# A change to a kernel

A Trainium2 kernel in Tile. Each change is traced through the code before it is run; then its result is given, and at the end why.

## The inputs

From the reference program:

~~~python
kernel_name = 'mk_gnn_resnorm_d1_gnn_r8_36cd62'
_drawn_inputs = setup_inputs
def setup_inputs(seed: int=0):
    np.random.seed(seed)
    _w = jnp.asarray
    def _rec_inputs():
        import jax
        import jax.numpy as jnp
        _gk = jax.random.key(seed)
        x = -0.000202 + 1 * jax.random.normal(jax.random.fold_in(_gk, 1), (12500, 128), jnp.float32)
        _s = jax.random.randint(jax.random.fold_in(_gk, 2), (100000,), 0, 12500, jnp.int32)
        _d = jax.random.randint(jax.random.fold_in(_gk, 3), (100000,), 0, 12500, jnp.int32)
        _loop = jnp.arange(12500, dtype=jnp.int32)
        src = jnp.concatenate([_s, _d, _loop])
        dst = jnp.concatenate([_d, _s, _loop])
        _o = jnp.argsort(dst, stable=True)
        src = src[_o]
        dst = dst[_o]
        edge_attr_128 = -4.21973e-05 + 0.999841 * jax.random.normal(jax.random.fold_in(_gk, 11), (212500, 128), jnp.float32)
        return (x, src, dst, edge_attr_128)
    x, src, dst, edge_attr_128 = _rec_inputs()
    def _L0_gnn_setup():
        import jax, jax.numpy as jnp
        import numpy as np
        NUM_HEADS = 8
        BN_EPS = 1e-05
        ATTN_EPS = 1e-06
        key = jax.random.key(seed)
        N, E, D = (6250, 75000, 128)
        ks = jax.random.split(key, 7)
        s = 1.0 / np.sqrt(D).astype(np.float32)
        return {'x': jax.random.normal(ks[0], (N, D), jnp.float32), 'edge_attr': jax.random.normal(ks[1], (E, D), jnp.float32), 'WQ': jax.random.normal(ks[2], (D, D), jnp.float32) * s, 'WK': jax.random.normal(ks[3], (D, D), jnp.float32) * s, 'WV': jax.random.normal(ks[4], (D, D), jnp.float32) * s, 'WE': jax.random.normal(ks[5], (D, D), jnp.float32) * s, 'bn_gamma': jnp.ones((D,), jnp.float32), 'bn_beta': jnp.zeros((D,), jnp.float32), 'edge_index': jax.random.randint(ks[6], (2, E), 0, N, dtype=jnp.int32)}
    _L0_gnn_all = _L0_gnn_setup()
    _L0_gnn_in = {k: v for k, v in _L0_gnn_all.items() if k in ('WQ', 'WK', 'WV', 'WE', 'bn_gamma', 'bn_beta')}
    del _L0_gnn_all
    return {'x': x, 'src': src, 'dst': dst, 'edge_attr_128': edge_attr_128, 'L0_gnn_WQ': _L0_gnn_in['WQ'], 'L0_gnn_WK': _L0_gnn_in['WK'], 'L0_gnn_WV': _L0_gnn_in['WV'], 'L0_gnn_WE': _L0_gnn_in['WE'], 'L0_gnn_bn_gamma': _L0_gnn_in['bn_gamma'], 'L0_gnn_bn_beta': _L0_gnn_in['bn_beta']}
def setup_inputs(seed=0):
    import zlib
    import numpy as np
    out = dict(_drawn_inputs(seed))
    spreads = {'L0_gnn_bn_gamma': (1.0, 0.2), 'L0_gnn_bn_beta': (0.0, 0.1)}
    factors = {}
    for name, (base, spread) in spreads.items():
        noise = np.random.default_rng([zlib.crc32(name.encode()), seed]).standard_normal(out[name].shape)
        drawn = base * np.exp(spread * noise) if base else spread * noise
        out[name] = jnp.asarray(drawn.astype(out[name].dtype))
    for name, factor in factors.items():
        out[name] = (out[name] * factor).astype(out[name].dtype)
    return out
~~~

## The kernel

This version passes the check below. Parts that the changes do not touch are left out, as marked.

~~~python
from contextlib import ExitStack
import concourse.bass as bass
import concourse.tile as tile
from concourse import mybir
from concourse.bass import ds
from concourse._compat import with_exitstack
F32 = mybir.dt.float32
BF16 = mybir.dt.bfloat16
U8 = mybir.dt.uint8
I32 = mybir.dt.int32
AF = mybir.ActivationFunctionType
OP = mybir.AluOpType
AX = mybir.AxisListType
ET = mybir.EngineType
P = 128
# ... lines 16 to 46 stand in the diff
    assert n > 1 and len(sizes) % 2 == 0
    starts = [sum(sizes[:g]) for g in range(len(sizes))]
    cuts = list(range(0, N - 64, CH)) + [N - 64, N]
    due = {}
    at = [t * N // T for t in starts]
    low = [max(0, a - MARGIN) for a in at]
    high = [min(N, a + MARGIN) for a in at]
    for j, c in enumerate(cuts[1:]):
        need = (c + (64 if c < N - CH else 24)) * T
        g = next((g for g, t in enumerate(starts) if t * N >= need), None)
        if g is not None:
            due.setdefault(g, []).append(j)
            low[g] = max(low[g], c)
    shift = [a // RING * RING - PAD + RING * wraps(a, b) for a, b in zip(low, high)]
    return sizes, starts, cuts, due, [float(a) for a in low + high + shift]
def wraps(low, high):
    return high + WN > (low // RING + 1) * RING
def col_plan(sizes):
    full = sizes.count(U) // 2
    groups, end = [], P
    while FIRST_COL + -(-end // COLS) - 1 + COL_LAG < full:
        groups.append(max(NX, FIRST_COL + -(-end // COLS) - 1 + COL_LAG))
        end += P
    assert sorted(set(groups)) == groups
    return groups
def row_plan(sizes):
    full, used = sizes.count(U) // 2, set(col_plan(sizes))
    groups, end = [], P
    while True:
        g = FIRST_ROW + -(-end // SP_ROWS) + ROW_LAG
        while g in used:
# ... lines 78 to 81 left out
        groups.append(g)
        end += P
def v_plan(sizes):
    full, used = sizes.count(U) // 2, set(col_plan(sizes) + row_plan(sizes))
    tiles, at, end = [], [], P
    while True:
        m = FIRST_COL + -(-end // V_COLS)
        while (m - FIRST_COL) * COLS % P < COLS:
            m += 1
        g = m + COL_LAG - 1
        while g in used:
            g += 1
        if g >= full:
            return tiles, at
        used.add(g)
        tiles.append(g)
        at.append(m)
        end += P
def row_groups(sizes):
    return [2 * g for g in col_plan(sizes) + row_plan(sizes) + v_plan(sizes)[0]]
@with_exitstack
def gnn_kernel(
# ... lines 104 to 111 left out
    eaT: bass.AP,
# ... lines 113 to 121 left out
):
    nc = tc.nc
    N, D = out.shape
    T = src.shape[1]
    NW = dstb.shape[1]
    usizes, ustarts, cuts, due, bounds = plan(N, T)
    NG = NW // 2
    sizes = [usizes[2 * g] + usizes[2 * g + 1] for g in range(NG)]
    starts = [ustarts[2 * g] for g in range(NG)]
    NCH = len(cuts) - 1
    assert D == P and NW == len(usizes)
    ctx.enter_context(tc.manual_schedule())
    consts = ctx.enter_context(tc.tile_pool(name="consts", bufs=1))
# ... lines 135 to 140 stand in the diff
    tps = ExitStack()
    tab = tps.enter_context(tc.tile_pool(name="table", bufs=1))
    late = []
    kvd = dram.tile([N, 2 * P], F32, name="kvd")
    full = usizes.count(U) // 2
    hT = dram.tile([P, N], F32, name="hT")
# ... lines 147 to 158 stand in the diff
        n = min(SEC, T - s * SEC)
        t = wp.tile([P, SEC], I32, name=names, bufs=2)
        if s:
            nc.sync.dma_start(t[:, :n], of[:, s * SEC:s * SEC + n])
        return t
    def load_section(s):
        SRC[s] = section("srcs", s, src)
        REL[s] = section("rel", s, dst)
    def part(secs, e, n):
        a = e % SEC
        assert a + n <= SEC
        return secs[e // SEC][:, a:a + n]
    load_section(0)
    nc.scalar.dma_start(SRC[0][:, :nxg * G], src[:, :nxg * G])
# ... lines 173 to 177 left out
    def load_xT(upto):
        while loaded[0] < min(upto, N):
# ... lines 180 to 186 left out
    w_e = consts.tile([P, P], F32, name="w_e")
    gb = consts.tile([P, 2], F32, name="gb")
    def load_rest():
# ... lines 190 to 192 left out
        nc.scalar.dma_start(w_e, we)
        nc.scalar.dma_start(SRC[0][:, nxg * G:], src[:, nxg * G:SEC])
# ... lines 195 to 201 left out
    def xt_tile():
        if late:
            return late[0].tile([P, 4, P], F32, name="xtl", bufs=1)
        return tab.tile([P, 4, P], F32, name="xt", bufs=2)
    io_i = xt_tile().bitcast(I32)[:, 0, :]
# ... lines 207 to 209 left out
    nc.vector.tensor_copy(iota_ps, io_i)
# ... lines 211 to 213 left out
    nc.vector.tensor_scalar(ident, iota_ps, piota, None, op0=OP.is_equal)
# ... lines 215 to 223 left out
    nc.vector.memset(hx[:, N:], 0.0)
    stats = consts.tile([P, NCH, 6], F32, name="stats")
    KV, XG, SLOT, PAIR = {}, {}, {}, {}
    free = list(range(NSLOT))
    pending = list(range(nxg, NG))
    table = [False]
# ... lines 230 to 238 stand in the diff
        KV[g] = lambda a, b, c, n=P: v[:, a:b, c:c + n]
    def gather(out, table, e):
        return nc.gpsimd.indirect_dma_start(out=out, out_offset=None, in_=table,
                                            in_offset=bass.IndirectOffsetOnAxis(ap=part(SRC, e, 1), axis=0))
    queued = []
    BY = {}
    def by(key, step):
        BY[key] = step
        return step
    def issue(n=0):
        while len(queued) > n:
            f, *a = queued.pop(0)
            f(*a)
    def pace(step):
        if queued:
            f, *a = queued.pop(0)
            tc.add_manual_dep(f(*a).ins, step.ins.name,
                              mybir.DependencyInfo(mybir.DependencyClass.Sync, mybir.DependencyReason.DATA),
# ... lines 257 to 263 stand in the diff
    assert tot_rows % (2 * SP_ROWS) == 0 and row_tiles == sorted(row_tiles)
    v_tiles, v_at = v_plan(usizes)
    tot_v = len(v_tiles) * P
    apart = set(col_tiles + row_tiles + v_tiles)
    v_ids = consts.tile([P, 2 * V_COLS], I32, name="v_ids")
    nc.vector.memset(v_ids, 0)
    XV = {}
    row_ids = consts.tile([P, 2 * SP_ROWS], I32, name="row_ids")
# ... lines 272 to 274 left out
    BY_ROW = {}
    XC = {}
    nc.vector.memset(col_ids, 0)
    def load_ids(to, n, first, total):
        m, rest = divmod(total, n)
        for p, k, w in ((0, m, n), (m, 1, rest)):
            if w and k:
                nc.sync.dma_start(to[p:p + k, :w], bass.AP(
                    tensor=rsrc.tensor, offset=rsrc.offset + first + n * p, ap=[[n, k], [1, w]]))
    def load_col_ids():
        load_ids(col_ids, 2 * COLS, 0, tot)
        load_ids(row_ids, 2 * SP_ROWS, tot, tot_rows)
        load_ids(v_ids, 2 * V_COLS, tot + tot_rows, tot_v)
    OFFV = {}
    def load_v(g):
        q = g - FIRST_COL
        if 0 <= q < -(-tot_v // V_COLS):
            at = q % 2 * V_COLS
            _, OFFV[g] = nc.values_load_multi_w_load_instructions(
                v_ids[q // 2:q // 2 + 1, at:at + V_COLS], engines=(ET.DVE,), min_val=0, max_val=N - 1,
                skip_runtime_bounds_check_because="node ids")
    def fetch_v(g):
        for r, off in zip(range((g - FIRST_COL) * V_COLS, tot_v), OFFV.get(g, ())):
            k = r // P
            if r % P == 0:
                XV[k] = wp.tile([P, P], F32, name="xv", bufs=2)
            nc.vector.tensor_copy(XV[k][:, r % P:r % P + 1], hx[:, ds(off, 1)])
    OFFS = {}
    def load_cols(g, half):
        q = g - FIRST_COL
        if 0 <= q < -(-tot // COLS):
            at = q % 2 * COLS + half * LOAD
            _, offs = nc.values_load_multi_w_load_instructions(
                col_ids[q // 2:q // 2 + 1, at:at + LOAD], engines=(ET.Activation,), min_val=0, max_val=N - 1,
                skip_runtime_bounds_check_because="node ids")
            OFFS[g, half] = offs
    def fetch_cols(g, half):
        first = (g - FIRST_COL) * COLS + half * LOAD
        for r, off in zip(range(first, tot), OFFS.get((g, half), ())):
            k = col_tiles[r // P]
            if r % P == 0:
                XC[k] = late[0].tile([P, P], F32, name="xc", bufs=2)
            nc.scalar.activation(XC[k][:, r % P:r % P + 1], hx[:, ds(off, 1)], AF.Copy)
    def col_tile(g):
        q = (g - FIRST_COL) * COLS
        return col_tiles[q // P - 1] if 0 < q // P <= len(col_tiles) and q % P < COLS else None
    def fetch_rows(g):
        q = g - FIRST_ROW
        if not 0 <= q < tot_rows // SP_ROWS:
            return
        c = q % 2 * SP_ROWS
        _, offs = nc.values_load_multi_w_load_instructions(
            row_ids[q // 2:q // 2 + 1, c:c + SP_ROWS], engines=(ET.SP,), min_val=0,
            max_val=(N - 1) * 8 * P, skip_runtime_bounds_check_because="node ids")
        for r, off in enumerate(offs, q * SP_ROWS):
# ... lines 330 to 336 left out
    def rows_out(g):
        k = (g - FIRST_ROW - ROW_LAG + 1) * SP_ROWS // P - 1
        if 0 <= k < len(row_tiles) and g == FIRST_ROW + -(-P * (k + 1) // SP_ROWS) - 1 + ROW_LAG:
            w = nc.scalar.wait_ge(rows_in[k % NSEM], 16 * P * (k // NSEM + 1))
            tc.declare_fence(w.ins, group=f"rows{k}")
            step = nc.scalar.activation(KV[row_tiles[k]](G - 1, G, 0, 2 * P)[:, 0, :], BY_ROW[k], AF.Copy)
            tc.declare_no_dep(step.ins, group=f"rows{k}", reason="the semaphore of the rows")
    PAIRS = {}
# ... lines 345 to 351 stand in the diff
            k = col_tile(g) if col_tile(g) is not None else v_tiles[v_at.index(g)]
            nc.scalar.activation(KV[k](G - 1, G, 0, 2 * P)[:, 0, :], PAIRS[g], AF.Copy)
    def load_kv():
        while free and pending and table[0]:
            g = pending.pop(0)
            i = free.pop(0)
            kv_view(g, (i, slot(i)))
            for j in range(sizes[g] - (g in apart)):
                queued.append((gather, KV[g](j, j + 1, 0, 2 * P).rearrange("p a d -> p (a d)"), kvd,
# ... lines 361 to 363 left out
    for g in range(nxg):
        if g % 2 == 0:
            PAIR[g // 2] = free.pop(0)
            t = slot(PAIR[g // 2])
        XG[g] = t[:, (g % 2) * G * P:(g % 2 + 1) * G * P].rearrange("p (g d) -> p g d", d=P)
        for j in range(G):
            queued.append((gather, XG[g][:, j, :], x, g * G + j))
    for _ in range(11):
        f, *a = queued.pop(0)
        f(*a)
    turn = [0]
    def evac(o, i, act=None):
        turn[0] += 1
        if act or (act is None and turn[0] % 2):
            return nc.scalar.activation(o, i, AF.Copy)
        return nc.vector.tensor_copy(o, i)
    def wide():
# ... lines 381 to 387 stand in the diff
        ps = turned()
        for j in range(4):
            nc.tensor.transpose(ps[:, j, :], XG[g][:, a + j, :], ident)
        evac(XT[g, a], ps, act)
    def project(g, a, ps_kv, act=None):
        for c in (0, 2):
            ps = ps_kv()
# ... lines 395 to 401 stand in the diff
        return f(g) if 0 <= g < NG else None
    runs = []
    for w, k in enumerate(usizes):
        if runs and runs[-1][2] == k and runs[-1][1] - runs[-1][0] < RUN:
            runs[-1][1] = w + 1
        else:
            runs.append([w, w + 1, k])
    def rel(e, n):
        return part(REL, e, n).bitcast(F32)
    def vw(r, as_int=False):
        a = part(REL, ustarts[r[0]], (r[1] - r[0]) * r[2])
# ... lines 413 to 417 left out
    keep = consts.tile([P, NG], F32, name="keep")
    carry = consts.tile([P, NG], F32, name="carry")
    bad = consts.tile([P, len(runs) + 1], F32, name="bad")
# ... lines 421 to 432 left out
    def locate_ring():
        def line(k):
            t = xt_tile().rearrange("p a b -> p (a b)")[0:1, :NW]
# ... lines 436 to 438 left out
        assert NW <= 4 * P
        at, by = line(0), line(1)
        nc.vector.tensor_tensor(at, at, base_f[0:1, :], op=OP.max)
        nc.vector.tensor_tensor(at, at, by, op=OP.min)
        by = line(2)
        nc.vector.tensor_tensor(ring_i, at, by, op=OP.subtract)
        nc.vector.tensor_tensor(at, at, base_f[0:1, :], op=OP.not_equal)
        nc.vector.memset(bad[:, len(runs):], 0.0)
        nc.vector.tensor_reduce(bad[0:1, len(runs):], at, axis=AX.X, op=OP.add)
    def locate():
# ... lines 449 to 451 left out
        of = lim.rearrange("p (g h) -> p g h", h=2)
        for h in (0, 1):
            r = slice(h * WN, (h + 1) * WN)
            nc.vector.tensor_scalar(keep[r], of[r, :, h], wiota[r], None, op0=OP.is_gt)
        nc.vector.memset(carry[:WN], 0.0)
        nc.vector.tensor_scalar(carry[WN:], of[WN:, :, 1], wiota[WN:], None, op0=OP.is_equal)
        nc.vector.tensor_scalar(lim, lim, WN - 0.5, None, op0=OP.min)
    def place(r):
# ... lines 460 to 472 stand in the diff
            nc.tensor.transpose(ps[:n], of, ident)
            row = wp.tile([P, P], U8, name="relrow", bufs=2)
            nc.vector.tensor_copy(row[:n], ps[:n])
            if apart:
                for h in (0, 1):
                    nc.scalar.dma_start(relT[h, t // 2:(t + n) // 2, :], row[h * n // 2:(h + 1) * n // 2])
            else:
                nc.scalar.dma_start(rel_end[t - full * G:t - full * G + n, :], row[:n])
    RB = {}
    def places(h, g, n):
        return bass.AP(tensor=relT.tensor, offset=relT.offset + (h * full + g) * U * P, ap=[[0, WN], [1, n * U * P]])
    def load_quad(q):
        t = late[0].tile([P, RQ, U * P], U8, name="rbq", bufs=2)
# ... lines 486 to 489 left out
    quads = range(-(-2 * LATE // RQ), sizes.count(G) // RQ)
    def load_rel(g):
        if g // RQ in quads:
            return
        RB[g] = wp.tile([P, U * P], U8, name="rb", bufs=2)
        for h in (0, 1):
            t, n = ustarts[2 * g + h] - full * G, usizes[2 * g + h]
# ... lines 497 to 507 left out
    def norm_first():
        nc.vector.bn_aggr(pre[:, 1:3], stats[:, :NPRE, :])
        nc.vector.tensor_tensor(stats[:, NPRE - 1, 3:6], pre, npre, op=OP.mult)
    def norm_scale(at=0):
# ... lines 512 to 520 left out
    def check(i):
        if i < len(runs):
            tmp = xt_tile().rearrange("p a b -> p (a b)")[:, :RUN * U] \
                .rearrange("p (g k) -> p g k", k=U)
            r = runs[i]
# ... lines 526 to 528 left out
            if r[0] % 2 == 0 and r[2] > 1:
                first = [a[:, :n].rearrange("p (a b) k -> p a b k", b=min(n, 2))[:, :, 0, :k]
                         for a in (v, vw(r), bc(lim, r))]
                nc.vector.tensor_tensor(*first, op=OP.is_ge)
            else:
                assert r[1] - r[0] == 1
            nc.vector.scalar_tensor_tensor(v, vw(r), 0.0, v, op0=OP.is_lt, op1=OP.add,
                                           accum_out=bad[:, i:i + 1])
        elif i == len(runs):
            t = wp.tile([P, 1], F32, name="bad1", bufs=1)
# ... lines 539 to 541 left out
            ps = spare_ps
            nc.tensor.matmul(ps[0:1, 0:1], t, ones, start=True, stop=True)
            nc.vector.tensor_copy(bad_i, ps[0:1, 0:1])
    B4 = 4 * P
    NY = -(-N // B4)
    assert B4 == CH
    XR = {}
    todo = list(range(NY - 2))
    done = set()
    def width(i):
        return min(B4, N - i * B4)
# ... lines 553 to 559 stand in the diff
    def old(i):
# ... lines 561 to 585 stand in the diff
            n = 2 if g % 2 == 0 and g + 1 < NG else 1
            _, at = nc.values_load_multi_w_load_instructions(
                base_i[0:1, 2 * g:2 * (g + n)], engines=(ET.Activation,), min_val=0, max_val=N,
                skip_runtime_bounds_check_because="node ids")
            for k in range(n):
                BASE[g + k] = at[2 * k:2 * k + 2]
        XW[g] = wp.tile([P, P], F32, name="xw", bufs=8)
        for h in (0, 1):
            nc.scalar.activation(XW[g][:, h * WN:(h + 1) * WN], hx[:, ds(BASE[g][h], WN)], AF.Copy)
    def onehot(g):
        n, m = usizes[2 * g], usizes[2 * g + 1]
        k = n + m
        t = wp.tile([P, G * WN + 1], F32, name="oh", bufs=3)
        one = t[:, :k * WN].rearrange("p (a b) -> p a b", b=WN)
        OH[g] = [one[:, j, :] for j in range(k)] + [t[:, G * WN:]]
        r = rel(starts[g], k)
        nc.vector.tensor_tensor(OH[g][k], r[:, n - 1:n], lim[:, 2 * g:2 * g + 1], op=OP.is_equal)
        by(("one", g), nc.vector.tensor_tensor(one, iota_ps[:, None, :WN].to_broadcast([P, k, WN]),
                                               r[:, :, None].to_broadcast([P, k, WN]), op=OP.is_equal))
    def turned_onehot(g):
        OT[g] = wp.tile([P, U * P], F32, name="ot", bufs=2)
        if usizes[2 * g] == usizes[2 * g + 1] == U:
            by(("ot", g), nc.vector.tensor_scalar(OT[g], RB[g], wiota, None, op0=OP.is_equal))
        else:
            for h in (0, 1):
                r, m = slice(h * WN, (h + 1) * WN), usizes[2 * g + h] * P
                nc.vector.tensor_scalar(OT[g][r, :m], RB[g][r, :m], wiota[r], None, op0=OP.is_equal)
    PQ, QS = {}, {}
    def q_mm(g):
        PQ[g] = sum_ps[:, W:W + P]
        return nc.tensor.matmul(PQ[g], XW[g], w_q, start=True, stop=True)
# ... lines 617 to 653 stand in the diff
        for a, b in ranges(g, h):
            step = nc.vector.tensor_reduce(SS[g][:, a:b, :], KV[g](a, b, 0).rearrange("p t (h d) -> p t h d", d=DH),
                                           axis=AX.X, op=OP.add)
        PARTS.setdefault(g, []).append(step)
    def clip_exp(g, h=None):
        a, b = (0, nt(g)) if h is None else halves(g)[h]
        if not h:
            MSG[g] = wp.tile([P, G, W], F32, name="msg", bufs=2)
# ... lines 662 to 664 left out
        nc.scalar.activation(MSG[g][:, a:b, P:], s, AF.Exp)
    def message(g, h=None):
        for a, b in ranges(g, h):
            step = nc.vector.tensor_tensor(
                MSG[g][:, a:b, :P].rearrange("p t (h d) -> p t h d", d=DH),
                KV[g](a, b, P).rearrange("p t (h d) -> p t h d", d=DH),
                exp_ps(g)[:, a:b, :, None].to_broadcast([P, b - a, H, DH]), op=OP.mult)
        SENT[g] = step
        if g in SLOT and h != 0:
            free.append(SLOT[g])
            load_kv()
    def gather_sum(g):
        AGG[g] = sum_ps[:, :W]
        n, m = usizes[2 * g:2 * g + 2]
        assert min(n, m) > 1
        for j in range(max(n, m)):
            if j == min(n, m) - 1:
                if g:
                    nc.tensor.matmul(AGG[g][0:1, :], carry[:, g - 1:g], OS[g - 1], start=False, stop=False)
                nc.tensor.matmul(AGG[g][WN:WN + 1, :], OH[g][n + m], MSG[g][:, n - 1, :], start=False, stop=False)
            for h, k in ((0, n), (1, m)):
                if j < k:
                    by(("sum", g), nc.tensor.matmul(AGG[g][h * WN:(h + 1) * WN], OH[g][h * n + j],
                                                    MSG[g][:, h * n + j, :], start=(j == 0), stop=(j == k - 1)))
    def sums_out(g):
        OS[g] = wp.tile([P, W], F32, name="os", bufs=2)
        nc.scalar.activation(OS[g], AGG[g], AF.Copy)
    def denom(g):
        RZ[g] = wp.tile([P, H], F32, name="rz", bufs=2)
        nc.vector.tensor_scalar(RZ[g], OS[g][:, P:], 1e-6, None, op0=OP.add)
    def recip(g):
        nc.vector.reciprocal(RZ[g], RZ[g])
    def attn(g):
        AT[g] = wp.tile([P, P], F32, name="at", bufs=2)
        nc.vector.scalar_tensor_tensor(
            AT[g].rearrange("p (h d) -> p h d", d=DH), OS[g][:, :P].rearrange("p (h d) -> p h d", d=DH),
            keep[:, g:g + 1], RZ[g][:, :, None].to_broadcast([P, H, DH]), op0=OP.mult, op1=OP.mult)
# ... lines 702 to 708 stand in the diff
    def x_out(g):
        if g not in AT_RING:
            n = 2 if g % 2 == 0 and g + 1 < NG else 1
            _, at = nc.values_load_multi_w_load_instructions(
                ring_i[0:1, 2 * g:2 * (g + n)], engines=(ET.Activation,), min_val=0, max_val=2 * PAD + RING - WN,
                skip_runtime_bounds_check_because="clipped")
            for k in range(n):
                AT_RING[g + k] = at[2 * k:2 * k + 2]
        for h in (0, 1):
            w, at, new = 2 * g + h, AT_RING[g][h], NEW[g][:, h * WN:(h + 1) * WN]
# ... lines 719 to 722 left out
    def bn_part(j):
        nc.vector.bn_stats(stats[:, j, :], in_ring(cuts[j], cuts[j + 1] - cuts[j]))
        done.add(j)
# ... lines 726 to 730 left out
    def table_rows(b):
        t = table_tile(b // 4)
        for q in range(b, min(b + 4, NB), 2):
            ps = wide()
            m = min(2, NB - q)
            for i in range(m):
# ... lines 737 to 739 left out
                nc.tensor.matmul(ps[:n, i, :], at, w_kv, start=True, stop=True)
            fl = min(m, N // P - q)
            if fl:
                step = evac(t[:, q - b:q - b + fl, :], ps[:, :fl, :])
            if fl < m:
                nc.vector.tensor_copy(t[:n, q - b + fl, :], ps[:n, fl, :])
# ... lines 746 to 749 left out
            nc.sync.dma_start(kvd[b * P:(b + full) * P, :].rearrange("(c p) d -> p c d", p=P), t[:, :full, :])
        if b + 4 > N // P and N % P:
            r0 = N // P * P
            nc.sync.dma_start(kvd[r0:N, :], t[:N - r0, N // P - b, :])
        while len(queued) > max(0, nxg * G - 11 - 12 * (b // 4 + 1) // 5):
            pace(step)
# ... lines 756 to 763 stand in the diff
    first_step = NQ - len(steps) - 5
    assert first_step > 3 and max(piece) < first_step + 14
    windows = {first_step + 2: (0, 1), first_step + 8: (2, 3)}
    for q in range(NQ):
        for w in windows.get(q, ()):
            q_window(w)
# ... lines 770 to 772 left out
        for g, a in piece.get(q, []):
            if a == 0:
                i = free.pop(0)
                kv_view(g, (i, slot(i)))
            turn_x(g, a)
        table_rows(4 * q)
        for g, a in piece.get(q, []):
# ... lines 780 to 784 left out
    while queued:
# ... lines 786 to 789 left out
    load(1)
# ... lines 791 to 797 left out
    placed = {i: max(4, r[0] // 2 - 12) for i, r in enumerate(runs)}
    checks = {NG // 8: [0], NG - 6: [len(runs)]}
    for i in range(1, len(runs)):
        checks.setdefault(placed[i] + 2, []).append(i)
    assert max(placed.values()) + 2 < NG - 6
    steady[0] = True
    def bn_parts(a, b):
        for w in range(a, b):
            for j in due.get(w, []):
# ... lines 807 to 813 stand in the diff
    def part_of_x(i, ps):
        for k, m in blocks(i):
            nc.tensor.matmul(ps[:m, k, :], old(i)[:, k * P:k * P + m], cent, start=(k == 0), stop=False)
    PX = {}
    def ahead(i):
        if i in AHEAD:
            r = BANKS[i % len(BANKS)]
            PX[i] = psp.tile([P, 4, P], F32, name=r, bufs=BANKS.count(r))
# ... lines 822 to 825 left out
    def share(g):
        denom(g)
        recip(g)
        attn(g)
    for g in range(NG - 2):
        within(load_rel, g + 3)
# ... lines 832 to 839 stand in the diff
        load_cols(g, 0)
        fetch_cols(g, 0)
        load_cols(g, 1)
        within(clip_exp, g)
        within(turned_onehot, g + 2)
        if g >= 2:
# ... lines 846 to 853 stand in the diff
        cols_mm(g)
        paced = g >= LATE + 4
        if not paced:
# ... lines 857 to 869 stand in the diff
        fetch_v(g)
        within(add_x, g - 3)
        within(q_mm, g + 3)
        within(gather_sum, g - 1)
        if paced:
            pace(BY["sum", g - 1])
        within(x_out, g - 3)
        within(q_out, g + 3)
        within(sums_out, g - 1)
        if g == 2:
            load_last()
            nc.vector.tensor_scalar(row_ids, row_ids, 8 * P, None, op0=OP.mult)
        if g % (RUN // 2) == 2 and g > 2 and (g // (RUN // 2) + 1) * SEC < T:
            load_section(g // (RUN // 2) + 1)
        for i, r in enumerate(runs):
# ... lines 885 to 887 left out
        while free and todo and todo[0] in done and not pending:
            load_x()
        bn_parts(2 * g - 7, 2 * g - 5)
        if g == NG - 4:
            assert done >= set(range(NPRE))
            norm_first()
        if g == LATE - 1:
            tps.close()
            late.append(tps.enter_context(tc.tile_pool(name="late", bufs=1)))
        if g == LATE - 2:
            free.append(NSLOT)
            load_kv()
    last = NG - 1
    g = last - 1
    within_checks(g)
    within_checks(last)
    flag = [nc.values_load(bad_i[0:1, 0:1], min_val=0, max_val=1 << 20,
# ... lines 905 to 911 stand in the diff
    eh_mm(last)
# ... lines 913 to 919 stand in the diff
    clip_exp(g)
    x_out(g - 2)
    ahead(0)
    share(g - 1)
    message(g, 0)
    message(g, 1)
    while todo:
        load_x()
# ... lines 928 to 937 stand in the diff
    ahead(2)
    scores(last, 1)
    clip_exp(last, 1)
    message(last, 0)
    message(last, 1)
    nc.scalar.activation(warm, eps, AF.Sqrt)
    gather_sum(last)
# ... lines 945 to 947 left out
    sums_out(last)
    x_out(g)
    ahead(3)
    share(last)
    add_x(last)
    bn_parts(2 * g - 1, 2 * last + 1)
    for i in (4, 5, 6):
        ahead(i)
    x_out(last)
    for j in range(NCH):
        if j not in done:
# ... lines 959 to 963 left out
    if pairs[-1][-1] < NY - 1:
        pairs.append([NY - 1])
    if len(pairs[-1]) > 1 and width(NY - 1) < B4:
        pairs[-1:] = [[NY - 2], [NY - 1]]
    on_vector = {7, 8, 9} & {i for i in range(NY) if width(i) == B4 and i not in AHEAD}
    by_four = {i for i in range(NY) if width(i) == B4 and i not in AHEAD}
    by_reduce = {0, 2} | {i for i in range(3, NY, 2) if width(i) == B4}
    def last_stage(fin, bank, PX):
# ... lines 972 to 978 left out
        def residual(i):
            c, n = i * B4, width(i)
            if i in AHEAD:
                return
            Y[i] = fin.tile([P, B4], F32, name="y", bufs=8)
# ... lines 984 to 986 left out
            if i in on_vector:
                nc.vector.scalar_tensor_tensor(y, h, ab[:, 0:1], x_i, op0=OP.mult, op1=OP.add)
            else:
                t = fin.tile([P, B4], F32, name="ah", bufs=2)[:, :n]
                t = by4(t) if i in by_four else t
                nc.gpsimd.tensor_scalar(t, h, ab[:, 0:1], ab[:, 1:2], op0=OP.mult, op1=OP.add)
                nc.gpsimd.tensor_tensor(y, t, x_i, op=OP.add)
        def split_shift():
            ps = bank(7)[:65, 0, :]
            nc.tensor.matmul(ps, ab[:, 1:2].to_broadcast([P, 65]), cent, start=True, stop=True)
            rest = fin.tile([P, P], F32, name="rest", bufs=1)
            mid = fin.tile([P, P], BF16, name="mid", bufs=1)
            nc.scalar.activation(shift[:65], ps, AF.Copy)
            nc.vector.tensor_sub(rest[:65], ps, shift[:65])
# ... lines 1001 to 1004 left out
        def centred(i):
            PY[i] = ps = PX[i] if i in PX else bank(i)
            c, full = i * B4, i in AHEAD
            if i == 0:
                split_shift()
            if full:
                if i not in PX:
                    part_of_x(i, ps)
                for k, m in blocks(i):
                    nc.tensor.matmul(ps[:m, k, :], new(i)[:, k * P:k * P + m], scaled_cent, start=False,
                                     stop=False)
            if i < 2:
                nc.tensor.matmul(ps, ab[:, 1:2].to_broadcast([P, P]), cent[:, None, :].to_broadcast([P, 4, P]),
                                 start=False, stop=True)
            elif full or i in on_vector:
                nc.tensor.matmul(ps, pick[:65], shift[:65, None, :].to_broadcast([65, 4, P]), start=not full,
                                 stop=full)
            if not full:
                whole = i in on_vector
                for k, m in blocks(i):
                    nc.tensor.matmul(ps[:m, k, :], Y[i][:, k * P:k * P + m], cent, start=not whole,
# ... lines 1026 to 1029 left out
        def variance(p):
# ... lines 1031 to 1034 left out
            for h, i in sorted(enumerate(p), key=lambda e: e[1] not in by_reduce):
# ... lines 1036 to 1045 left out
        def scaled(p):
# ... lines 1047 to 1049 left out
            for h, i in enumerate(p):
                bl = blocks(i)
                c, fb = i * B4, sum(m == P for _, m in bl)
                if fb:
                    nc.vector.tensor_tensor(o[:, h, :fb, :], PY[i][:, :fb, :],
                                            v[:, h, :fb, :].to_broadcast([P, fb, P]), op=OP.mult)
# ... lines 1056 to 1059 left out
                for k, m in bl[fb:]:
                    nc.vector.tensor_scalar(o[:m, h, k, :], PY[i][:m, k, :], v[:m, h, k, :], None, op0=OP.mult)
                    nc.scalar.dma_start(out[c + k * P:c + k * P + m, :], o[:m, h, k, :])
        nc.vector.tensor_scalar(scaled_cent, cent, ab[:, 0:1], None, op0=OP.mult)
# ... lines 1064 to 1076 left out
    with tc.tile_pool(name="fin", bufs=3) as fin:
        last_stage(fin, lambda i: psp.tile([P, 4, P], F32, name=BANKS[i % 8], bufs=BANKS.count(BANKS[i % 8])), PX)
    pps.close()
    with tc.If(flag[0] != 0):
        any_order(tc, N, T, hx, xT, src, dst, eaT, w_q, w_e, kvd, dram, ident, stats, cuts)
# ... lines 1082 to 1085 left out
        with tc.tile_pool(name="fin", bufs=3) as fin, \
                tc.tile_pool(name="fps", bufs=8, space=bass.MemoryType.PSUM) as fps:
            last_stage(fin, lambda i: fps.tile([P, 4, P], F32, name="ps_y", bufs=8), {})
def any_order(tc, N, T, hx, xT, src, dst, eaT, w_q, w_e, kvd, dram, ident, stats, cuts):
# ... lines 1090 to 1093 left out
    with tc.tile_pool(name="ao", bufs=1) as ap, \
            tc.tile_pool(name="ao_ps", bufs=1, space=bass.MemoryType.PSUM) as pp:
# ... lines 1096 to 1098 left out
        for b in range(NB + 1):
            nc.sync.dma_start(acc[b * P:(b + 1) * P, :], zero)
            qs = ap.tile([P, P], F32, name="qs", bufs=2)
            if b < NB:
                n = min(P, N + P - b * P)
                ps = pp.tile([P, P], F32, name="ps_q", bufs=2)
# ... lines 1105 to 1112 left out
        ea = ap.tile([P, P], F32, name="ea1")
        kv = ap.tile([P, 2 * P], F32, name="kv1")
        qe = ap.tile([P, P], F32, name="qe1")
# ... lines 1116 to 1119 left out
        with tc.For_i(0, T) as t:
# ... lines 1121 to 1133 left out
            eh = pp.tile([P, P], F32, name="ps_e1")
# ... lines 1135 to 1148 left out
        for b in range(NB):
# ... lines 1150 to 1159 left out
            ps = pp.tile([P, P], F32, name="ps_q", bufs=2)
# ... lines 1161 to 1164 left out
def lay_out(x, src, dst, edge_attr_128, L0_gnn_WQ, L0_gnn_WK, L0_gnn_WV, L0_gnn_WE, L0_gnn_bn_gamma,
            L0_gnn_bn_beta):
    import numpy as np
    x, src, dst, ea = (np.asarray(a) for a in (x, src, dst, edge_attr_128))
    N, E = x.shape[0], src.shape[0]
    T = -(-E // P)
    sizes, starts, _, _, thr = plan(N, T)
    def tiles(a, fill):
# ... lines 1173 to 1177 left out
    eaT = np.zeros((P, T * P), np.float32)
# ... lines 1179 to 1193 left out
def kernel(**inputs):
# ... lines 1195 to 1197 left out
    N = np.asarray(inputs["x"]).shape[0]
    arrays = lay_out(**inputs)
    nc = bacc.Bacc("TRN2", target_bir_lowering=False, num_devices=1)
    args = [nc.dram_tensor(k, a.shape, mybir.dt.from_np(a.dtype), kind="ExternalInput").ap()
            for k, a in arrays.items()]
    args.append(nc.dram_tensor("out", (N, P), F32, kind="ExternalOutput").ap())
# ... lines 1204 to 1207 left out
~~~

## The check

Each version is built for the chip and then run in the instruction-level simulator with its race detector on. The run must end, and the outputs must be finite and agree with the reference within bounds. A version can fail by a data race, a semaphore race, a deadlock, NaN or inf, wrong values, a read of memory that it has not written, or a refusal by the build. The simulator fills memory that was never written with NaN and refuses most reads of bytes that still belong to an earlier tile. Tile gives a tile its slot at its first write; tiles of one tag take their slots in the order in which the code first writes them, while other ready work may be reordered; a deadlock over slots is found when the kernel is built.

## Change 1, to the kernel above

~~~diff
--- before.py
+++ after.py
@@ -16,31 +16,34 @@
 H = 8
 DH = 16
 W = P + H
-G = 8
-U = 4
+G = 12
+U = 6
+B = 4
 WN = 64
 CH = 512
-NSLOT = 8
-NX = 8
+NSLOT = 5
+NX = 6
 EARLY = 3
-RUN = 64
+RUN = 48
 ROWS = P
-LATE = 8
+LATE = 6
 RQ = 4
 SEC = RUN * U
 RING = 1024
 MARGIN = 64
 PAD = 2 * MARGIN + WN
-COLS = 32
+COLS = 48
 LOAD = 16
-FIRST_COL = 8
+FIRST_COL = 6
 COL_LAG = 3
-SP_ROWS = 8
-FIRST_ROW = 8
+SP_ROWS = 12
+FIRST_ROW = 6
 ROW_LAG = 2
 NSEM = 6
-V_COLS = 12
+V_COLS = 18
 LAST = [3, 2]
+FULL_BANKS = [("ps_e", (0, 1, 2, 3), "eeee"), ("ps_e", (4, 5, 6, 7), "qqee"), ("ps_e", (8, 9, 10, 11), "eeqq"),
+              ("ps_e", (4, 5, 10, 11), "eeee"), ("ps_q", (0, 1, 2, 3), "qqqq"), ("ps_q", (6, 7, 8, 9), "qqqq")]
 def plan(N, T):
     n, r = divmod(T - sum(LAST), U)
     sizes = [U] * n + [r] * (r > 0) + list(LAST)
@@ -135,6 +138,7 @@
     dram = ctx.enter_context(tc.tile_pool(name="dram", bufs=1, space=bass.MemoryType.DRAM))
     rows = ctx.enter_context(tc.tile_pool(name="rows", bufs=1))
     lps = ExitStack()
+    PSUM = {"ps_e": 4, "ps_q": 2}
     pps = ExitStack()
     psp = pps.enter_context(tc.tile_pool(name="psum", bufs=1, space=bass.MemoryType.PSUM))
     wp = lps.enter_context(tc.tile_pool(name="work", bufs=2))
@@ -147,12 +151,12 @@
     assert usizes[:2 * full] == [U] * (2 * full)
     relT = dram.tile([2, full * U, P], U8, name="relT")
     rel_end = dram.tile([T - full * G, P], U8, name="rel_end")
-    small_ps = psp.tile([P, 4, P], F32, name="ps_m", bufs=1)
+    small_ps = psp.tile([P, 4 * P], F32, name="ps_m", bufs=1)
     sum_ps = psp.tile([P, 4 * P], F32, name="ps_a", bufs=1)
-    iota_ps, spare_ps = psp.tile([P, 4, P], F32, name="ps_i", bufs=1)[:, 0, :], sum_ps[:, W + P:W + 2 * P]
+    iota_ps, spare_ps = small_ps[:, 2 * P:3 * P], sum_ps[:, W + P:W + 2 * P]
     def exp_ps(g):
-        c = (g % 2) * G * H
-        return small_ps[:, 3, c:c + G * H].rearrange("p (t h) -> p t h", h=H)
+        c = 4 * P - (g % 2 + 1) * G * H
+        return small_ps[:, c:c + G * H].rearrange("p (t h) -> p t h", h=H)
     nxg = min(NX, sum(k == G for k in sizes))
     SRC, REL = {}, {}
     def section(names, s, of):
@@ -230,9 +234,9 @@
     steady = [False]
     def slot(i):
         return rows.tile([P, 2 * G * P], F32, name=f"slot{i}")
-    first = slot(NSLOT).rearrange("p (h c d) -> p h c d", h=2, d=2 * P)
+    first = slot(NSLOT).rearrange("p (h c d) -> p h c d", c=B, d=2 * P)
     def table_tile(q):
-        return first[:, q % 4] if q % 4 < 2 else tab.tile([P, 4, 2 * P], F32, name="t", bufs=2)
+        return first[:, q % 6] if q % 6 < 3 else tab.tile([P, B, 2 * P], F32, name="t", bufs=3)
     def kv_view(g, t):
         SLOT[g] = t[0]
         v = t[1].rearrange("p (g d) -> p g d", d=2 * P)
@@ -257,7 +261,7 @@
                               reason="pace")
     col_tiles = col_plan(usizes)
     tot = len(col_tiles) * P
-    assert -(-tot // (2 * COLS)) <= P and COLS == 2 * LOAD
+    assert -(-tot // (2 * COLS)) <= P and COLS % LOAD == 0
     col_ids = consts.tile([P, 2 * COLS], I32, name="col_ids")
     row_tiles = row_plan(usizes)
     tot_rows = len(row_tiles) * P
@@ -345,7 +349,7 @@
     def cols_mm(g):
         t = XC[col_tile(g)] if col_tile(g) is not None else XV[v_at.index(g)] if g in v_at else None
         if t is not None:
-            PAIRS[g] = edge_bank(g).rearrange("p a b -> p (a b)")[:, :2 * P]
+            PAIRS[g] = small_ps[:, :2 * P]
             nc.tensor.matmul(PAIRS[g], t, w_kv, start=True, stop=True)
     def cols_out(g):
         if g in PAIRS:
@@ -381,7 +385,7 @@
         t = psp.tile([P, 4, P], F32, name="ps_q", bufs=2) if turn[0] % 2 else turned()
         return t.rearrange("p (a b) d -> p a (b d)", b=2)
     def turned():
-        return psp.tile([P, 4, P], F32, name="ps_e", bufs=3)
+        return psp.tile([P, 4, P], F32, name="ps_e", bufs=PSUM["ps_e"])
     XT = {}
     def turn_x(g, a, act=None):
         XT[g, a] = xt_tile()
@@ -395,7 +399,7 @@
             for j in (0, 1):
                 nc.tensor.matmul(ps[:, j, :], XT[g, a][:, c + j, :], w_kv, start=True, stop=True)
             evac(KV[g](a + c, a + c + 2, 0, 2 * P), ps, act)
-        if a and (g % 2 or g == nxg - 1):
+        if a == G - B and (g % 2 or g == nxg - 1):
             free.append(PAIR[g // 2])
             load_kv()
     def within(f, g):
@@ -460,13 +464,13 @@
         nc.vector.tensor_copy(vw(r), vw(r, True))
         nc.vector.tensor_tensor(vw(r), vw(r), bc(base_f, r), op=OP.subtract)
         end = ustarts[r[0]] + (r[1] - r[0]) * r[2]
-        for t in range(ustarts[r[0]], end, P):
-            n = min(P, end - t)
+        for t in range(ustarts[r[0]], end, P // G * G):
+            n = min(P // G * G, end - t)
             ps, of = spare_ps, rel(t, n)
             apart = t + n <= full * G
             assert (t % G == n % G == 0) if apart else t >= full * G
             if apart:
-                turned_of = wp.tile([P, P], F32, name="relby", bufs=1)
+                turned_of = xt_tile()[:, 0, :]
                 nc.vector.tensor_copy(turned_of[:, :n].rearrange("p (h w j) -> p h w j", h=2, j=U),
                                       of.rearrange("p (w h j) -> p h w j", h=2, j=U))
                 of = turned_of[:, :n]
@@ -553,7 +557,7 @@
     def load_x():
         t, a = slot(free.pop(0)), todo[0] * B4
         k = 0
-        while k < 4 and todo and todo[0] in done:
+        while k < 2 * G * P // B4 and todo and todo[0] in done:
             XR[todo.pop(0)] = t[:, k * B4:(k + 1) * B4]
             k += 1
         nc.sync.dma_start(t[:, :k * B4], hT[:, a:a + k * B4])
@@ -561,25 +565,24 @@
         return hx[:, i * B4:i * B4 + width(i)]
     def new(i):
         return XR[i] if i in XR else in_ring(i * B4, width(i))
-    EA, OH, OT, XW, BASE, MSG, QE, OS, AT, AGG = ({} for _ in range(10))
+    EA, OH, OT, XW, BASE, MSG, OS, AT, AGG = ({} for _ in range(9))
     def nt(g):
         return sizes[g]
     def halves(g):
         return [(0, usizes[2 * g]), (usizes[2 * g], nt(g))]
+    def banks(g):
+        if nt(g) == G:
+            return FULL_BANKS
+        return [(name, range(a, b), kind * (b - a)) for name, kind in (("ps_e", "e"), ("ps_q", "q"))
+                for a, b in halves(g)]
     def load(i):
-        gs = range(2 * i, min(2 * i + 2, NG))
-        if not gs:
-            return
-        t, n = wp.tile([P, 2, G, P], F32, name="ea", bufs=2), sum(nt(g) for g in gs)
-        assert nt(2 * i) == G or len(gs) == 1
-        for k, g in enumerate(gs):
-            EA[g] = t[:, k]
-        nc.sync.dma_start(t.rearrange("p c a b -> p (c a b)")[:, :n * P],
-                          eaT[:, starts[2 * i] * P:(starts[2 * i] + n) * P])
+        EA[i] = wp.tile([P, G, P], F32, name="ea", bufs=2)
+        nc.sync.dma_start(EA[i].rearrange("p a b -> p (a b)")[:, :nt(i) * P],
+                          eaT[:, starts[i] * P:(starts[i] + nt(i)) * P])
     def project_main(g):
-        half = [table_tile(2 * (g % 2) + a) for a in (0, 1)]
-        KV[g] = lambda a, b, c, n=P: half[a // 4][:, a % 4:a % 4 + b - a, c:c + n]
-        for a in (0, 4):
+        part = [table_tile(3 * (g % 2) + a) for a in range(G // B)]
+        KV[g] = lambda a, b, c, n=P: part[a // B][:, a % B:a % B + b - a, c:c + n]
+        for a in range(0, G, B):
             project(g, a, lambda: turned().rearrange("p (a b) d -> p a (b d)", b=2), True)
     def q_window(g):
         if g not in BASE:
@@ -617,37 +620,54 @@
     def q_out(g):
         QS[g] = wp.tile([P, P], F32, name="qs", bufs=2)
         nc.scalar.activation(QS[g], PQ[g], AF.Copy, scale=0.25)
-    EH = {}
-    def edge_bank(g):
-        return psp.tile([P, 4, P], F32, name="ps_e", bufs=3)
+    BANK, FACTOR = {}, {}
     def eh_mm(g):
-        EH[g] = []
-        for a, b in halves(g):
-            t = edge_bank(g)
-            for j in range(a, b):
-                by(("eh", g), nc.tensor.matmul(t[:, j - a, :], EA[g][:, j, :], w_e, start=True, stop=True))
-            EH[g].append(t)
+        BANK[g] = []
+        for name, tiles, kinds in banks(g):
+            BANK[g].append(psp.tile([P, B, P], F32, name=name, bufs=PSUM[name]))
+            for k, (j, kind) in enumerate(zip(tiles, kinds)):
+                FACTOR[kind, g, j] = BANK[g][-1][:, k, :]
+                if kind == "e":
+                    by(("eh", g), nc.tensor.matmul(FACTOR["e", g, j], EA[g][:, j, :], w_e, start=True, stop=True))
     def qe_mm(g):
-        QE[g] = [psp.tile([P, 4, P], F32, name="ps_q", bufs=2) for _ in (0, 1)]
         for j in range(U):
             for h in (0, 1):
                 if j < usizes[2 * g + h]:
                     r = slice(h * WN, (h + 1) * WN)
-                    by(("qe", g), nc.tensor.matmul(QE[g][h][:, j, :], OT[g][r, j * P:(j + 1) * P], QS[g][r],
-                                                   start=True, stop=True))
+                    by(("qe", g), nc.tensor.matmul(FACTOR["q", g, h * usizes[2 * g] + j],
+                                                   OT[g][r, j * P:(j + 1) * P], QS[g][r], start=True, stop=True))
     SENT, PARTS = {}, {}
     SS, RZ = {}, {}
     def ranges(g, h=None):
         if h is not None:
             return [halves(g)[h]]
-        return halves(g) if g < nxg and g not in SLOT else [(0, sizes[g])]
-    def products(g, hs=(0, 1)):
-        for of in (EH, QE):
-            for i in hs:
-                a, b = halves(g)[i]
-                kv = KV[g](a, b, 0)
-                step = nc.vector.tensor_tensor(kv, kv, of[g][i][:, :b - a, :], op=OP.mult)
-                PARTS.setdefault(g, []).append(step)
+        return [(a, a + B) for a in range(0, G, B)] if g < nxg and g not in SLOT else [(0, sizes[g])]
+    def in_runs(g, tiles):
+        runs = [[tiles[0], tiles[0] + 1]]
+        for j in tiles[1:]:
+            if j == runs[-1][1] and (g in SLOT or j % B):
+                runs[-1][1] += 1
+            else:
+                runs.append([j, j + 1])
+        return runs
+    def products(g, which=None):
+        for i, (_, tiles, _) in enumerate(banks(g)):
+            if which is not None and i not in which:
+                continue
+            by_k, runs = BANK[g][i][:, :len(tiles), :], in_runs(g, tiles)
+            if g in SLOT and len(runs) == 2:
+                (a, b), (c, d) = runs
+                n = b - a
+                assert c - a == G // 2 and d - c == n
+                kv = KV[g](0, G, 0).rearrange("p (h t) d -> p h t d", h=2)[:, :, a:b, :]
+                step = nc.vector.tensor_tensor(kv, kv, by_k.rearrange("p (h t) d -> p h t d", h=2), op=OP.mult)
+            else:
+                k = 0
+                for a, b in runs:
+                    kv = KV[g](a, b, 0)
+                    step = nc.vector.tensor_tensor(kv, kv, by_k[:, k:k + b - a, :], op=OP.mult)
+                    k += b - a
+            PARTS.setdefault(g, []).append(step)
     def scores(g, h=None):
         if not h:
             SS[g] = wp.tile([P, G, H], F32, name="s", bufs=1)
@@ -702,7 +722,7 @@
     NEW = {}
     def add_x(g):
         NEW[g] = ps = (psp.tile([P, 4, P], F32, name="ps_q", bufs=2)[:, 0, :] if NG - 3 <= g < NG - 1 else
-                       small_ps[:, 1, :] if g >= NG - 4 else sum_ps[:, W + P:W + 2 * P])
+                       small_ps[:, P:2 * P] if g >= NG - 4 else sum_ps[:, W + P:W + 2 * P])
         nc.tensor.matmul(ps, AT[g], ident, start=True, stop=False)
         return nc.tensor.matmul(ps, ident, XW[g], start=False, stop=True)
     AT_RING = {}
@@ -756,8 +776,8 @@
     NQ = -(-NB // 4)
     early = min(EARLY, nxg)
     piece = {}
-    for k in range(2 * early):
-        piece.setdefault(3 + k * (NQ - 4) // (2 * early), []).append((k // 2, 4 * (k % 2)))
+    for k in range(G // B * early):
+        piece.setdefault(3 + k * (NQ - 4) // (G // B * early), []).append((k // (G // B), B * (k % (G // B))))
     steps = [[(locate,)], [(place, runs[0])], [(locate_ring,)], [(q_mm, 0), (q_out, 0)],
              [(load_rel, 0)], [(load, 0)], [(load_rel, 1)], [], [], [], [(turned_onehot, 0)],
              [(turned_onehot, 1)]]
@@ -807,7 +827,7 @@
                 bn_part(j)
                 keep_h(j)
     AHEAD = [0, 1, 2, 3, 4, 5, 6, 12, 18]
-    BANKS = ["ps_e", "ps_e", "ps_e", "ps_q", "ps_q", "ps_i", "ps_a", "ps_m"]
+    BANKS = ["ps_e", "ps_e", "ps_e", "ps_e", "ps_q", "ps_q", "ps_a", "ps_m"]
     def blocks(i):
         n = width(i)
         return [(k, min(P, n - k * P)) for k in range(-(-n // P))]
@@ -832,8 +852,7 @@
         if (g + 6) % RQ == 0 and (g + 6) // RQ in quads:
             load_quad((g + 6) // RQ)
         fetch_rows(g)
-        if g % 2:
-            load((g - 1) // 2 + 2)
+        within(load, g + 2)
         within(products, g)
         within(scores, g)
         load_v(g)
@@ -846,8 +865,8 @@
             share(g - 2)
         late_x = g + 1 < nxg and g + 1 not in SLOT
         if late_x:
-            turn_x(g + 1, 0, True)
-            turn_x(g + 1, 4, True)
+            for a in range(0, G, B):
+                turn_x(g + 1, a, True)
             project_main(g + 1)
         within(eh_mm, g + 1)
         within(qe_mm, g + 1)
@@ -857,13 +876,16 @@
             issue()
         else:
             issue(G)
-            for step in (SENT[g - 1], PARTS[g][1], BY["eh", g + 1], PARTS[g][3], PARTS[g][4], BY["qe", g + 1]):
+            for step in (SENT[g - 1], PARTS[g][0], PARTS[g][1], BY["eh", g + 1], *PARTS[g][2:7], BY["qe", g + 1]):
                 pace(step)
         within(onehot, g + 1)
         if paced:
             pace(BY["one", g + 1])
         within(message, g)
-        fetch_cols(g, 1)
+        for k in range(1, COLS // LOAD):
+            if k > 1:
+                load_cols(g, k)
+            fetch_cols(g, k)
         within(q_window, g + 4)
         cols_out(g)
         rows_out(g)
@@ -905,7 +927,7 @@
                            skip_runtime_bounds_check_because="a count")]
     denom(g - 2)
     recip(g - 2)
-    products(g, (0,))
+    products(g, (0, 1, 2))
     attn(g - 2)
     add_x(g - 3)
     issue()
@@ -913,7 +935,7 @@
     gather_sum(g - 1)
     x_out(g - 3)
     sums_out(g - 1)
-    products(g, (1,))
+    products(g, (3, 4, 5))
     qe_mm(last)
     add_x(g - 2)
     scores(g)
@@ -928,10 +950,10 @@
     gather_sum(g)
     sums_out(g)
     onehot(last)
-    products(last, (0,))
+    products(last, (0, 2))
     scores(last, 0)
     clip_exp(last, 0)
-    products(last, (1,))
+    products(last, (1, 3))
     add_x(g - 1)
     x_out(g - 1)
     ahead(1)
~~~

### Trace

1. The diff, hunk by hunk.
- Constants: G=12, U=6, NSLOT=5, NX=6, RUN=48, LATE=6, COLS=48, SP_ROWS=12, V_COLS=18, and a new FULL_BANKS.
- PSUM names: `ps_e` 4, `ps_q` 2, `ps_i` gone; `small_ps` becomes [P, 512] and holds pairs, iota and exp.
- `first` splits into three table tiles; tag `t` has bufs 3.
- `cols_mm` moves to `small_ps[:, :2 * P]`.
- `project` frees its pair at a == 8; `place` steps by 120 and uses `xt_tile()`; `load_x` takes 6 blocks.
- `load` works per group; `eh_mm`, `qe_mm` and `products` run by bank.
- `add_x` columns, `piece`, `BANKS`, the main-loop loads, turns and pacing, and the tail products change.

2. Plan numbers. T = ceil(212500/128) = 1661, and 1661-5 = 1656 = 276*6, so r = 0. There are 278 windows, NG = 139, full = 138. `NW <= 4 * P` holds. SEC = 288 is divisible by 12, so a group never crosses a section.

3. Asserts on the side tiles. Col tile c sits at 8+ceil(128c/48): 11, 14, 16, ..., with c = 48 at 136. Row tile n sits at 8+ceil(128n/12): n = 1 gives 19, n = 12 gives 136. That one is used by a column tile, so `while g in used` must move it; 137 is free and below 138. n = 13 gives 147, past the end. So 12 row tiles, 1536 rows. Does `tot_rows % (2 * SP_ROWS) == 0` hold? 1536 = 64*24, yes, provided the loop body left out steps by one. It would fail for 11 tiles, which makes this a narrow point.

4. Timing of the row tiles. For k = 11, `rows_out` fires at 6+128-1+2 = 135, with (135-7)*12//128-1 = 11. The target 137 comes later and 135 lies inside the loop (g to 136). For k = 0, g = 18 gives 132//128-1 = 0. Twelve does not divide 128, so a fetch straddles tiles; the loop runs by `r`, but its body is left out.

5. Columns. Loads cover k = 0, 1, 2 at `q % 2 * 48 + 16k`, so at most 96 columns. Tile 0 completes at g = 8. `cols_mm(9)`: q = 144, 144//128 = 1, 144%128 = 16 < 48, so tile 11 is filled at g = 9. After message(9), KV[11] already has a slot. V tiles pick m with remainder at least 48, so no collision with `col_tile`.

6. Slots at the start. Pairs take 0, 1, 2; free = [3, 4]. Groups 0 and 1 take 3 and 4. Does group 2 find a slot? The pieces fall at q = 3, 5, 7, 10, 12, 14, 17, 19, 21 (NQ = 25). Piece (1, 8) at 14 frees pair 0, and piece (2, 0) at 17 pops it. `max(piece) < first_step + 14` is 21 < 22, with 12 printed steps and first_step 8.

7. Late groups 3, 4, 5. `table_tile(3*(g%2)+a)`: groups 3 and 5 take three `t` tiles, group 4 takes `first`. `first` is freed at the end of g = 4, after message(4). `tab` closes at the end of g = 5, after message(5). The first quad is q = 3 at g = 6, once `late` exists; `xc` also starts at g = 6.

8. Three turns against two `xt` slots. `for a in range(0, G, B): turn_x(g + 1, a, True)` writes XT[0], XT[4] and XT[8] before `project_main` reads any, while `xt` has bufs=2. Is that a cycle? The first write of XT[8] is an evac on ScalarE and waits for the four matmuls reading XT[0]. Those sit on TensorE after the transposes of a = 8, which do not wait for that evac. Their PSUM: turns hold three `ps_e` tiles, project c = 0 takes the fourth, and c = 2 takes the tile of turn 0, already evacuated. BANK[g] was consumed by `products(g)` earlier. So both reads of XT[0] complete without ScalarE going on, and then XT[8] gets its slot. There is no engine cycle, but the matmuls must be placed ahead of the evac. Under `manual_schedule` each engine keeps its written order, but the engines may interleave; an allocator strictly code-ordered across the engines would refuse. This stays the main risk.

9. FULL_BANKS coverage. e: 0-3, 6, 7, 8, 9, then 4, 5, 10, 11. q: 4, 5, 10, 11, 0-3, 6-9. Each of 12 tiles gets both factors once. `products` on bank 3: runs (4,6), (10,12), c-a = 6 = G//2, d-c = 2. For table groups, runs split at multiples of 4, so no view crosses a part.

10. Row tiles in one bank. The Trainium skill's PSUM page says TensorE writes from different row tiles may not meet in one bank. In `qe_mm`, h = 0 contracts partitions 0-63 and writes q 0-5, in banks 1 and 4. h = 1 writes 6-11, in banks 2 and 5. No bank receives both halves. The `e` matmuls in banks 1 and 2 use all rows, so they share rows with either half. Every group there is a single start/stop matmul, so cleared bits lose nothing.

11. `small_ps` overlap. exp is at 416:512 for even g and 320:416 for odd. iota is at 256:384, so odd exp overwrites iota columns 64 and up. Later reads are `iota_ps[:, None, :WN]`, 256:320; the full read for `ident` is before. Pairs at 0:256 and NEW at 128:256 are tracked as one tensor, and the two matmuls of `add_x` are adjacent.

12. The last group. `banks(138)` gives e(0-2), e(3-4), q(0-2), q(3-4); `products(last, (0, 2))` and `(1, 3)` match the halves. In `ps_e` order: four of group 137, two of the last, then ahead 0 to 3, each reusing a tile already multiplied. `ps_q` for ahead 4 and 5 follows NEW 136 and 137, read by `x_out` before. PSUM totals 4+2+1+1 = 8 banks.

13. `place`. Runs of 288 give 120, 120, 48, and the last 120, 96, all multiples of 12. relT rows t//2 equal 6 per group, as `places` reads. Section s loads at 24(s-1)+2, its run is placed at 24s-12, its quad read at 24s-6. Section 0 was checked at g = 17, before 26.

14. Pacing. A slot group has six products and one score, so PARTS[g][2:7] exists; ten plus two paces serve up to 12 gathers. EA[g+2] takes the slot of EA[g], read at g-1.

15. Space in bytes per partition. Slots are 9*8192 = 73728 before and 6*12288 = 73728 after. ea -4096, rb +512, oh +3072, ot +2048, msg +4352, sections +512, relby -512, ids about +200, `t` +4096; arrays by NG and NW shrink by some thousand. Net growth is about 6 KiB or less. The constants left out prevent forming the total, so a refusal cannot be excluded.

16. Weighing. Nothing printed gives a wrong index, unordered access or unwritten read. Remaining risks, in build order: SBUF space, the slot order of XT[8], and the row-plan assert. The riskiest new access is the third `xt_tile` write, closed by the TensorE reads of XT[0] not depending on ScalarE's later evac. The forecast is a pass.

Verdict before the run: it passes the check (chance of passing: 70 in 100).

### Result

The version passed the check. It also gave the right result on a Trainium2 chip.

## Why change 1 passed

A near version failed with a data race:

~~~text
PsumBankConflict: PSUM bank conflict (core 0): PE WRITE(ps_q_854) and the earlier PE WRITE(ps_q_854) both use PSUM bank 6, partitions 0-31, and nothing orders them: the earlier instruction is PE instruction #190 and engine PE is only synchronized with PE instructions through #174. PSUM collision: two Tensor Engine matmuls from different row tiles (stationary operands at SBUF partitions 64 and 0, tiling mode 64x128) write the same PSUM bank quadrant (partitions 0-127 and 0-127) without ordering. The PE array runs different row tiles of one tiling mode concurrently; on trn2 this is NRT error 1004 (PSUM_COLLISION) at 4 or more fp32 columns per matmul and silently wrong sums at 1-2 columns.
[cut]
~~~

From that version to this one (the hunks that bear on the fault; 9 others are left out):

~~~diff
--- before.py
+++ after.py
@@ -43,4 +43,6 @@
 V_COLS = 18
 LAST = [3, 2]
+FULL_BANKS = [("ps_e", (0, 1, 2, 3), "eeee"), ("ps_e", (4, 5, 6, 7), "qqee"), ("ps_e", (8, 9, 10, 11), "eeqq"),
+              ("ps_e", (4, 5, 10, 11), "eeee"), ("ps_q", (0, 1, 2, 3), "qqqq"), ("ps_q", (6, 7, 8, 9), "qqqq")]
 def plan(N, T):
     n, r = divmod(T - sum(LAST), U)
@@ -569,8 +572,8 @@
         return [(0, usizes[2 * g]), (usizes[2 * g], nt(g))]
     def banks(g):
-        return [(a, a + B) for a in range(0, G, B)] if nt(g) == G else halves(g)
-    def in_bank(of, g, j):
-        i, a = next((i, a) for i, (a, b) in enumerate(banks(g)) if a <= j < b)
-        return of[g][i][:, j - a, :]
+        if nt(g) == G:
+            return FULL_BANKS
+        return [(name, range(a, b), kind * (b - a)) for name, kind in (("ps_e", "e"), ("ps_q", "q"))
+                for a, b in halves(g)]
     def load(i):
         EA[i] = wp.tile([P, G, P], F32, name="ea", bufs=2)
@@ -618,22 +621,20 @@
         QS[g] = wp.tile([P, P], F32, name="qs", bufs=2)
         nc.scalar.activation(QS[g], PQ[g], AF.Copy, scale=0.25)
-    EH = {}
-    def edge_bank(g):
-        return psp.tile([P, 4, P], F32, name="ps_e", bufs=3)
+    BANK, FACTOR = {}, {}
     def eh_mm(g):
-        EH[g] = []
-        for a, b in banks(g):
-            t = edge_bank(g)
-            for j in range(a, b):
-                by(("eh", g), nc.tensor.matmul(t[:, j - a, :], EA[g][:, j, :], w_e, start=True, stop=True))
-            EH[g].append(t)
+        BANK[g] = []
+        for name, tiles, kinds in banks(g):
+            BANK[g].append(psp.tile([P, B, P], F32, name=name, bufs=PSUM[name]))
+            for k, (j, kind) in enumerate(zip(tiles, kinds)):
+                FACTOR[kind, g, j] = BANK[g][-1][:, k, :]
+                if kind == "e":
+                    by(("eh", g), nc.tensor.matmul(FACTOR["e", g, j], EA[g][:, j, :], w_e, start=True, stop=True))
     def qe_mm(g):
-        QE[g] = [psp.tile([P, B, P], F32, name="ps_q", bufs=3) for _ in banks(g)]
         for j in range(U):
             for h in (0, 1):
                 if j < usizes[2 * g + h]:
                     r = slice(h * WN, (h + 1) * WN)
-                    by(("qe", g), nc.tensor.matmul(in_bank(QE, g, h * usizes[2 * g] + j), OT[g][r, j * P:(j + 1) * P],
-                                                   QS[g][r], start=True, stop=True))
+                    by(("qe", g), nc.tensor.matmul(FACTOR["q", g, h * usizes[2 * g] + j],
+                                                   OT[g][r, j * P:(j + 1) * P], QS[g][r], start=True, stop=True))
     SENT, PARTS = {}, {}
     SS, RZ = {}, {}
~~~

The rule is on the PSUM skill page, and the near version's message repeats it: TensorE writes from different row tiles of one tiling mode must not meet unordered in one bank quadrant.

`qe_mm` contracts `OT[g][r, ...]` with `r` at partitions 0 or 64, so the two halves of a group are different row tiles. With U=6 and four-tile banks, a plain split puts 4-7 together: 4 and 5 come from half 0, 6 and 7 from half 1. The near version did this through `banks(g)` and `in_bank`. Its loop writes 6 and 7 at j=0 and 1 (partition 64), then 4 and 5 at j=4 and 5 (partition 0), all in one `ps_q` tile. The message names partitions 64 and 0, mode 64x128 and `ps_q_854`. The exact pair is likely one of 6, 7 against one of 4, 5.

`FULL_BANKS` prevents it. Half 0's q products go to banks "qqee" (4, 5) and "qqqq" (0-3), half 1's to "eeqq" (10, 11) and "qqqq" (6-9). The "e" matmuls sharing two of those banks use all 128 rows, so they are not another row tile of mode 64x128. The kernel before the change gave each half its own `ps_q` tile. The passing version ran correctly on the chip.

The trace in hindsight. Step 10 decided it: h=0 writes banks 1 and 4, h=1 banks 2 and 5, as recounted from `FULL_BANKS`.

Step 3 is false about where the row tiles sit. Its place for n = 1, 19, is already taken by column tile c = 4 (8+ceil(512/48)), and row tile n starts on column tile 4n for all twelve, so `while g in used` must move every one of them, not the twelfth alone. The count of 12 and the assert are unaffected.

Step 16's "in build order" is also wrong: the row-plan assert stands in the code before any call of `turn_x`.

Step 13's "Section s loads at 24(s-1)+2" is printed only for s of 2 and above: `g > 2` excludes g=2, and section 1's load is left out.

Step 15's "about 6 KiB or less" was a guess: its listed terms without the repeated slots sum to 10184 bytes, and the shrinkage is not counted.

Steps 3 and 4 leaned on left-out lines of `row_plan` and `fetch_rows`.

The result settles the space, the row-plan assert, and the third `xt_tile()` write of step 8, which step 16 ranked above the bank sharing.

To carry over. When a change regroups matmul outputs into PSUM banks, and the matmuls contract different partition halves, list for every bank which stationary start partitions write it. Two different row tiles of one tiling mode that write the same PSUM bank quadrant need an ordering or separate banks.
